# A change to a kernel

A Trainium2 kernel in raw Bass. Each change is traced through the code before it is run; then its result is given, and at the end why.

## The inputs

From the reference program:

~~~python
kernel_name = 'mk_seq_postln_d2_jaxref_r8_c25c16'
~~~

The reference program's inputs, by name, type and shape:

~~~text
L0_attn_x: float32 [8, 256, 128]
L0_attn_Wqkv: float32 [128, 384]
L0_attn_bqkv: float32 [384]
L0_attn_Wproj: float32 [128, 128]
L0_attn_bproj: float32 [128]
L0_ffn_W_exp: float32 [128, 512]
L0_ffn_b_exp: float32 [512]
L0_ffn_up_weights: float32 [9, 256, 2, 2]
L0_ffn_up_bias: float32 [512]
L0_ffn_down_weights: float32 [9, 256, 2, 2]
L0_ffn_W_con: float32 [512, 128]
L0_ffn_b_con: float32 [128]
L0_ffn_down_bias: float32 [128]
L1_attn_Wqa: float32 [128, 64]
L1_attn_Wqb: float32 [64, 128]
L1_attn_Wkva: float32 [128, 32]
L1_attn_Wkvb: float32 [32, 64]
L1_attn_Wout: float32 [128, 128]
L1_attn_bout: float32 [128]
L1_ffn_w_gate: int32 [384, 128]
L1_ffn_w_up: int32 [384, 128]
L1_ffn_w_down: int32 [128, 384]
~~~

## The kernel

This version passes the check below. Parts that the changes do not touch are left out, as marked.

~~~python
import numpy as np
import concourse.bass as bass
from concourse import mybir
from contextlib import ExitStack
NB = 8
T = 256
W = 128
P = 128
H = 16
D = W // H
TOK = NB * T
NT = TOK // P
QT = T // P
HU = 512
HC = HU // P
LOW = 7
HS = 384
SC = HS // P
DEQUANT = float(np.float32(1.0 / 127.0))
QLORA, KVLORA, KVH = 64, 32, 4
FT = 512
NF = TOK // FT
FS = FT // P
EPS = 1e-5
SCALE = float(D) ** -0.5
MASKED = -1e30
BATCHES = 2 * NB
HEADS = BATCHES * H
QUADS = HEADS // 4
STRIPS, GROUPS, STRIP = 4, 4, 32
PARTS, SPREADS = 2, 6
QK_RING, V_RING, E_RING, LN_RING, BANKS = 2, 3, 4, 3, 8
VCOL, VPAD, BLOCK = 32, 264, 32
FAC = 2 ** (LOW + 1) - 2
QUAD, LEAD = 4, 12
AT_MT, HURRY = (-4, 4), BATCHES - 2
AT_QK, AT_QK1, AT_ROPE, AT_HIGH, AT_LOW, AT_SPREAD, AT_CAST = (-44, -36), -48, -36, -32, -28, -24, (-16, -12)
AT_UP0, AT_GELU, AT_DN0, AT_LN0, AT_XT0 = (52, 52, 56, 56), 60, (64, 68), 72, 76
FFN1 = {b: ((40, 40, 48), 64, 68) for b in range(NB, BATCHES)}
FFN1.update({BATCHES - 4: ((40, 40, 52), 60, 68), BATCHES - 3: ((40, 44, 52), 60, 64),
             BATCHES - 2: ((36, 40, 40), 52, 56), BATCHES - 1: ((32, 32, 32), 40, 44)})
SHARED = range(NB, BATCHES - 4)
LATE_GATES = {(BATCHES - 3, 2): HEADS + 4, (BATCHES - 2, 0): HEADS + 8, (BATCHES - 2, 1): HEADS + 12, (BATCHES - 2, 2): HEADS + 12}
BXU, BXD, TURN, JOIN, BV, XB_AT, WF_AT, LATE = (4, 8), 16, 36, 36, 4, 16, 40, 0
AT_XB, AT_XB0 = 36, 88
FINAL = HEADS + 36
STEPS = range(0, FINAL, QUAD)
def batch_at(g, offset, layers=(0, 1)):
    b, rest = divmod(g - offset, H)
    return b if rest == 0 and 0 <= b < BATCHES and b // NB in layers else None
def attention_at(g, offset):
    for b in range(BATCHES):
        if g == H * b + offset + (QUAD if NB <= b < HURRY else 0):
            return b
    return None
def turned_at(g):
    for b in range(BATCHES):
        late = b % 2 == 0 if b < NB else b < BATCHES - 1
        if g == H * b + (AT_LN if b == BATCHES - 1 else AT_XT + QUAD if late else AT_XT):
            return b
    return None
def products_at(g):
    for b in range(BATCHES):
        first = 8 if b < NB and b % 2 == 0 else 12
        if g == H * b + first:
            return 2 * b
    b = attention_at(g, 16)
    return None if b is None else 2 * b + 1
AT_NORM, AT_PROJ, AT_LN, AT_XT = 20, 24, 28, 32
def projected_at(g):
    if g == 0:
        return 2
    for b in range(3, BATCHES):
        if g == H * b + (AT_QK[b % 2] if b < NB else AT_QK1):
            return b
    return None
def values_at(g):
    for b in range(1, BATCHES):
        if g == H * b - (4 if b <= NB else 8):
            return b
    return None
def ups_at(g):
    return [(b, c) for b in FFN1 for c in range(SC) if g == H * b + FFN1[b][0][c]]
def ffn1_at(g, i):
    for b in FFN1:
        if g == H * b + FFN1[b][i]:
            return b
    return None
def shared(i):
    return i // SC + NB in SHARED
def half_at(g, offsets):
    for t in range(2):
        if (b := batch_at(g, offsets[t])) is not None:
            return 2 * b + t
    return None
def order_of(m):
    return QUAD * (m // QUAD) + (m + 2) % QUAD + 1
def tile_at(g, offset):
    n, rest = divmod(g - offset, 2 * H)
    return n if rest == 0 and 0 <= n < NF else None
def block_kernel(nc, x_nat, x_t, wfirst, bfirst, wqk0, wv0, bqk0, bv0, wproj, bproj, u0, d0, fac_u, fac_d, bfw, bup, bcon, bdown,
                 wqa_t, wqb, wkva_t, wkvb, wout, bout, rope_c, rope_s, wi_all, const, causal, out):
    F32, F32R, I32 = mybir.dt.float32, mybir.dt.float32r, mybir.dt.int32
    ALU = mybir.AluOpType
    ACT = mybir.ActivationFunctionType
    AX = mybir.AxisListType
    ctx = ExitStack()
    with ctx:
        def sb(name, shape, dt=F32):
            return ctx.enter_context(nc.sbuf_tensor(name, shape, dt))
        def sem(name):
            return ctx.enter_context(nc.semaphore(name))
        wfirst_sb = sb("wfirst_sb", [P, GROUPS, 2, W])
        bfirst_sb = sb("bfirst_sb", [P, GROUPS, 2])
        wqk_sb = sb("wqk_sb", [P, 2, W])
        bqk_sb = sb("bqk_sb", [P, 2])
        wv_sb = sb("wv_sb", [P, W])
        bv_sb = sb("bv_sb", [P, 1])
        bv_all = sb("bv_all", [P, W])
        wproj_sb = sb("wproj_sb", [P, W])
        bproj_sb = sb("bproj_sb", [P, W])
        u_sb = sb("u_sb", [P, HC, W + 1])
        d_sb = sb("d_sb", [P, HC, W])
        up = [sb(f"up{i}", [P, HC, W + 1]) for i in range(2)]
        down = sb("down", [P, HC, W])
        own = sb("own", [P, HC, W + 1])
        other = sb("other", [P, HC, W + 1])
        room_a, room_c = sb("room_a", [P, 2 * GROUPS * T]), sb("room_c", [P, 4 * HC * FAC])
        def part(room, first, shape):
            size = int(np.prod(shape))
            names = "abcd"[:len(shape)]
            return room[:, first:first + size].rearrange(f"p ({' '.join(names)}) -> p {' '.join(names)}", **dict(zip(names, shape)))
        facs = [part(room_c, i * HC * FAC, [HC, FAC]) for i in range(2)]
        path = [part(room_c, (2 + i) * HC * FAC, [HC, FAC]) for i in range(2)]
        bfw_sb = sb("bfw_sb", [P, 2, 2, 2, HC])
        bup_sb = sb("bup_sb", [P, HC])
        bhid = sb("bhid", [P, HC])
        bcon_sb = sb("bcon_sb", [P, W])
        bdown_sb = sb("bdown_sb", [P, W])
        wup = sb("wup", [P, HU])
        wqa_sb = sb("wqa_sb", [QLORA, W])
        wqb_sb = sb("wqb_sb", [QLORA, W])
        wkva_sb = sb("wkva_sb", [KVLORA, W])
        wkvb_sb = sb("wkvb_sb", [KVLORA, 2 * W])
        wl1 = sb("wl1", [P, 3, W])
        wout_sb = sb("wout_sb", [P, W])
        bout_sb = sb("bout_sb", [P, W])
        ropec_sb = sb("ropec_sb", [P, 2, T])
        ropes_sb = sb("ropes_sb", [P, 2, T])
        wi = sb("wi", [P, 3, HS], I32)
        wf = sb("wf", [P, 3, HS])
        const_sb = sb("const_sb", [P, 3, P])
        id32 = const_sb[:, 0, :]
        mask_sb = sb("mask_sb", [P, T])
        half = sb("half", [P, FS])
        warm = sb("warm", [P, 1])
        xt = sb("xt", [P, TOK])
        xb = sb("xb", [P, NT, W])
        whole = part(room_a, 0, [GROUPS, 2, T])
        qk = sb("qk", [P, 2, T])
        parts = sb("parts", [P, 2, PARTS, 2, T])
        ry = part(room_c, 0, [2, T])
        rs = part(room_c, 2 * T, [2, T])
        spread_qk = sb("spread_qk", [P, GROUPS, 2, T])
        QK = sb("QK", [P, QK_RING, GROUPS, 2, T], F32R)
        V = sb("V", [P, V_RING, 4, VPAD])
        mx = sb("mx", [P, 2, QT, 8])
        mxp = sb("mxp", [P, 2, QT, P], F32R)
        const_r = sb("const_r", [P, 3, P], F32R)
        mt = sb("mt", [P, 2, T], F32R)
        masked_s = part(room_c, 4 * T, [2, T + P])
        E = sb("E", [P, E_RING, 4, 2 * T])
        turned = sb("turned", [P, 2, T])
        idle = turned[:, :, :].rearrange("p t n -> p (t n)")
        rec = sb("rec", [P, 2 * T // BLOCK, 2])
        at = sb("at", [P, 2, T // BLOCK, 2 * D])
        att = sb("att", [P, T])
        NA, N0, N1, NL = [{"r": sb(f"r_{k}", [P, n, W]), "stats": sb(f"stats_{k}", [P, n, 6]), "mv": sb(f"mv_{k}", [P, n, 2]),
                       "ve": sb(f"ve_{k}", [P, n]), "nm": sb(f"nm_{k}", [P, n]), "rstd": sb(f"rstd_{k}", [P, n]),
                       "ln": sb(f"ln_{k}", [P, ring, n, W])}
                      for k, n, ring in (("a", QT, LN_RING), ("f", FS, 2), ("g", QT, 2), ("l", QT, 1))]
        hid0 = part(room_a, 0, [HC, FT])
        hid1 = sb("hid1", [P, 2, SC, T])
        th = sb("th", [P, 2, T])
        gated = part(room_c, 8 * T, [2, T])
        banks = [ctx.enter_context(nc.psum_tensor(f"bank{i}", [P, 512], F32)) for i in range(BANKS)]
        ld = {n: sem(f"ld_{n}") for n in ("x0", "x1", "x", "first", "groups", "qk", "v", "id", "bf", "up", "bv", "bvc", "xb", "proj", "l1", "next", "rope", "gate")}
        v_clean, half_ready = sem("v_clean"), sem("half_ready")
        bv_ready, bproj_ready, xb0_ready, bnext_ready = sem("bv_ready"), sem("bproj_ready"), sem("xb0_ready"), sem("bnext_ready")
        last_ready = sem("last_ready")
        bv_ps = sem("bv_ps")
        idle_ready, first_ps, first_out, first_keys = sem("idle_ready"), sem("first_ps"), sem("first_out"), sem("first_keys")
        path_ready = [sem(f"path_ready{i}") for i in range(2)]
        mid_ready = sem("mid_ready")
        bx_ps, bx_out, bd_ps, bd_out = sem("bx_ps"), sem("bx_out"), sem("bd_ps"), sem("bd_out")
        up_ready, wup_ps, wup_ready, bhid_ready = sem("up_ready"), sem("wup_ps"), sem("wup_ready"), sem("bhid_ready")
        wl1_ps, wl1_ready, wf_ready = sem("wl1_ps"), sem("wl1_ready"), sem("wf_ready")
        pool_chain, dve_chain, act_chain = sem("pool_chain"), sem("dve_chain"), sem("act_chain")
        A = {n: sem(f"a_{n}") for n in (
            "qk_ps", "qk_out", "y_out", "rotated", "high_ready", "low_ready", "qk_ready", "v_ps", "v_ready", "sm_ps", "max_done", "mx_ready", "mt_ps", "mt_ready",
            "st_ps", "exp_done", "masked", "pv_ps", "turned", "rec_ready", "at_ready", "att_ready", "proj_ps",
            "res_done", "var_ready", "ln_ready", "xt_ps", "xt_ready", "xb_ready")}
        F0 = {n: sem(f"f0_{n}") for n in (
            "up_ps", "pre_ready", "hid_ready", "down_ps", "res_done", "var_ready", "ln_ready", "xt_ps", "xt_ready", "xb_ready")}
        F1 = {n: sem(f"f1_{n}") for n in (
            "up_ps", "th_ready", "gated", "product", "hid_ready", "down_ps", "res_done", "var_ready", "ln_ready")}
        spread_in = sem("spread_in")
        const_ready, mxp_clean = sem("const_ready"), sem("mxp_clean")
        swapped = [sem(f"swapped{i}") for i in range(2)]
        stored = [sem(f"stored{i}") for i in range(2)]
        def hidden_done(i):
            return (F1["product"], i + 1) if shared(i) else (F1["hid_ready"], i + 1 - SC * len(SHARED))
        def gate_done(i):
            return (F1["gated"], i + 1) if shared(i) else hidden_done(i)
        g_bank = {}
        block = ctx.enter_context(nc.Block())
        def over_partitions(vec):
            return vec.rearrange("(a n) -> a n", a=1).broadcast_to([P, W])
        def layer(b):
            return b // NB
        def place(m):
            b, h = divmod(m, H)
            return b, h // STRIPS, h % STRIPS
        @block.sync
        def _(sp):
# ... lines 226 to 244 left out
            def spread(b):
                sp.wait_ge(A["low_ready"], b)
                if b > 1:
                    sp.wait_ge(A["qk_ready"], 2 * (b - 1))
                for t in range(PARTS):
                    sp.dma_start(spread_qk[3 * t:P:4, :, :, :], parts[:, b % 2, t, :, :]).then_inc(spread_in, 16)
                for t in range(PARTS):
                    for s in range(2):
                        sp.dma_start(spread_qk[1 + t:P:4, :, s, :], parts[:, b % 2, (s + t) % 2, s, :]).then_inc(spread_in, 16)
# ... lines 254 to 257 left out
            for g in STEPS:
                if (b := batch_at(g, AT_SPREAD)) is not None and b >= 2:
                    spread(b)
                if (b := projected_at(g - QUAD)) is not None and layer(b) == 1:
                    sp.wait_ge(A["y_out"], b - NB + 1)
                    if b > NB:
# ... lines 264 to 278 left out
        def _(pe):
            last_reader = {}
            claimed = [0]
            def take(i, task, semaphore, value):
                if i in last_reader:
                    pe.wait_ge(*last_reader[i])
                last_reader[i] = (semaphore, value)
                g_bank[task] = banks[i]
                return banks[i]
            def claim(task, semaphore, value, g=0):
                i = claimed[0]
                claimed[0] += 1
                if g >= HEADS:
                    return take(i % BANKS, task, semaphore, value)
                assert i < QUAD
                if g + LEAD >= HEADS:
                    return take(QUAD + i, task, semaphore, value)
                if tile_at(g - QUAD, AT_GELU) is None:
                    i = ((0, 2, 3, 1) if g < NB * H else (2, 3, 0, 1))[i]
                return take(QUAD * (g // QUAD % 2) + i, task, semaphore, value)
            def max_scores(m, c):
                b, r, j = place(m)
                rows = slice(STRIP * j, STRIP * (j + 1))
                both = whole[rows, r, :, :] if b == 0 else QK[rows, b % QK_RING, r, :, :]
                if layer(b) == 0:
                    cols, keys = slice(c * T, (c + 1) * T), slice(0, T)
                else:
                    cols, keys = (slice(T, T + P), slice(0, P)) if c == 0 else (slice(0, T), slice(0, T))
                ins = nc.tensor.matmul(g_bank["max", m][:, cols], both[:, 0, c * P:(c + 1) * P], both[:, 1, keys], start=True, stop=True)
                if c == 0:
                    ins.then_inc(A["sm_ps"], 1)
            def exp_scores(m, c):
                b, r, j = place(m)
                rows = slice(STRIP * j, STRIP * (j + 1))
                both = whole[rows, r, :, :] if b == 0 else QK[rows, b % QK_RING, r, :, :]
                q0 = c * P if layer(b) == 1 else 0
                nc.tensor.matmul(g_bank["exp", m][:, c * T:(c + 1) * T - q0], both[:, 1, c * P:(c + 1) * P], both[:, 0, q0:T],
                                 start=(c == 0), stop=False)
            def less_maximum(m):
                b, r, j = place(m)
                rows = slice(STRIP * j, STRIP * (j + 1))
                ones, most = const_r[rows, 1 + r % 2, :], mt[rows, m // 8 % 2, :]
                if layer(b) == 0:
                    ins = nc.tensor.matmul(g_bank["exp", m][:, :].rearrange("p (c t) -> p c t", c=2), ones,
                                           most.unsqueeze(1).broadcast_to([STRIP, 2, T]), start=False, stop=True)
                else:
                    for c in range(2):
                        ins = nc.tensor.matmul(g_bank["exp", m][:, c * T:(c + 1) * T - c * P], ones, most[:, c * P:T],
                                               start=False, stop=(c == 1))
                ins.then_inc(A["st_ps"], 1)
            def banks_for_maxima(maxima, i):
                for m in maxima:
                    take(i % BANKS, ("max", m), A["max_done"], order_of(m))
                    i += 1
                for m in maxima:
                    b, r, j = place(m)
                    if b == 0 and m % QUAD == 2:
                        pe.wait_ge(first_out, 2 * r + 1)
                        if r == 0:
                            pe.wait_ge(first_keys, 1)
                    elif b and m % 8 == 2:
                        pe.wait_ge(A["qk_ready"], 2 * (b - 1) + m % H // 8 + 1)
            def banks_for_exps(exps, i):
                for m in exps:
                    take(i % BANKS, ("exp", m), A["exp_done"], m + 1)
                    i += 1
            def maxima_at_first(maxima, at):
                banks_for_maxima(maxima, at)
                for c in (1, 0):
                    for m in maxima:
                        max_scores(m, c)
            def first_exp_scores():
                banks_for_exps((0, 1), 2)
                for c in range(2):
                    for m in (0, 1):
                        exp_scores(m, c)
            def step_scores(g, at):
                ahead = range(g + LEAD, g + LEAD + QUAD)
                def come_off():
                    if g % 8 == 0:
                        pe.wait_ge(A["mt_ready"], g // 8 + 1)
                    for m in (g, g + 1):
                        less_maximum(m)
# ... lines 362 to 386 left out
            def last_scores(g):
                banks_for_exps(range(g, g + QUAD), 0)
                if g % 8 == 0:
                    pe.wait_ge(A["mt_ready"], g // 8 + 1)
                for long in range(2):
                    for m in range(g, g + QUAD):
                        exp_scores(m, long)
                for m in range(g, g + QUAD):
                    less_maximum(m)
            def project_group(r, i):
                bank = take(i, ("first", r), first_out, 2 * r + 1)
                if r == 0:
                    keys = take(i + 1, "keys", first_keys, 1)
                    pe.wait_ge(ld["x0"], 16)
                    pe.wait_ge(ld["first"], 32)
                elif r == 1:
                    pe.wait_ge(ld["groups"], 16)
                for s in range(2):
                    to = keys if r == 0 and s == 1 else bank
                    ins = nc.tensor.matmul(to[:, s * T:(s + 1) * T], wfirst_sb[:, r, s, :], xt[:, 0:T], start=True, stop=True)
                ins.then_inc(first_ps, 1)
            def turn_maxima(n, bank):
                pe.wait_ge(A["mx_ready"], n + 1)
                if n == 0:
                    pe.wait_ge(const_ready, 1)
                for q in range(QT):
                    ins = nc.tensor.matmul(bank[:, q * P:(q + 1) * P], mxp[:, n % 2, q, :], const_r[:, 0, :], start=True, stop=True)
                ins.then_inc(A["mt_ps"], 1)
            def project(b, bank):
                if layer(b) == 0:
                    if b == 1:
                        pe.wait_ge(ld["x1"], 16)
# ... lines 419 to 421 left out
                elif b % 2 == 0:
                    pe.wait_ge(F0["xt_ready"], (b - NB) // 2 + 1)
                    if b == NB:
                        pe.wait_ge(wl1_ready, 1)
                w = wqk_sb if layer(b) == 0 else wl1
                for s in range(2):
                    ins = nc.tensor.matmul(bank[:, s * T:(s + 1) * T], w[:, s, :], xt[:, (b % NB) * T:(b % NB + 1) * T], start=True, stop=True)
                ins.then_inc(A["qk_ps"], 1)
            def project_values(b, bank):
                if b == 0:
                    pe.wait_ge(ld["v"], 16)
                x0 = (b % NB) * T
                for k in range(QT):
                    ins = nc.tensor.matmul(bank[:, k * P:(k + 1) * P], xt[:, x0 + k * P:x0 + (k + 1) * P],
                                           wv_sb[:, :] if layer(b) == 0 else wl1[:, 2, :], start=True, stop=True)
                ins.then_inc(A["v_ps"], 1)
            def turn_tokens(b, g):
                bank = claim(("xt", b), A["xt_ready"], b + 1, g)
                pe.wait_ge(A["ln_ready"], b + 1)
                for q in range(QT):
                    ins = nc.tensor.transpose(bank[:, q * P:(q + 1) * P], NA["ln"][:, b % LN_RING, q, :], id32[:, :])
                ins.then_inc(A["xt_ps"], 1)
            def project_out(b, g):
                bank = claim(("proj", b), A["res_done"], b + 1, g)
                pe.wait_ge(A["att_ready"], b + 1)
                if b == 0:
                    pe.wait_ge(ld["bv"], 32)
                elif b == NB:
                    pe.wait_ge(ld["next"], 64)
                for q in range(QT):
                    ins = nc.tensor.matmul(bank[:, q * P:(q + 1) * P], att[:, q * P:(q + 1) * P],
                                           (wproj_sb if layer(b) == 0 else wout_sb)[:, :], start=True, stop=True)
                ins.then_inc(A["proj_ps"], 1)
            pe.wait_ge(idle_ready, 1)
# ... lines 456 to 471 left out
            for g in STEPS:
# ... lines 473 to 478 left out
                if (b := projected_at(g)) is not None:
                    semaphore, value = (A["qk_out"], 2 * b) if layer(b) == 0 else (A["y_out"], b - NB + 1)
                    project(b, claim(("qk", b), semaphore, value, g))
                if (b := turned_at(g)) is not None and b < BATCHES - 1:
                    turn_tokens(b, g)
                if attention_at(g, AT_PROJ) == BATCHES - 1:
# ... lines 485 to 496 left out
                            if n == 0:
                                pe.wait_ge(wup_ready, 1)
                        nc.tensor.matmul(bank[:, :], wup[:, c * P:(c + 1) * P], xt[:, n * FT:(n + 1) * FT],
                                         start=True, stop=True).then_inc(F0["up_ps"], 1)
                for b, c in ups_at(g):
                    i = b - NB
                    bank = claim(("up1", i, c), *gate_done(SC * i + c), g)
                    if c == 0:
                        pe.wait_ge(A["xt_ready"], b + 1)
                        if i == 0:
                            pe.wait_ge(wf_ready, 2)
                    for s in range(2):
                        ins = nc.tensor.matmul(bank[:, s * T:(s + 1) * T], wf[:, s, c * P:(c + 1) * P],
                                               xt[:, i * T:(i + 1) * T], start=True, stop=True)
                    ins.then_inc(F1["up_ps"], 1)
                if (b := ffn1_at(g, 1)) is not None:
                    i = b - NB
                    bank = claim(("dn1", i), F1["res_done"], i + 1, g)
                    pe.wait_ge(*hidden_done(SC * i + SC - (2 if b == BATCHES - 1 else 1)))
                    for q in range(QT):
                        for c in range(SC):
                            if q == 0 and c == SC - 1 and b == BATCHES - 1:
                                pe.wait_ge(*hidden_done(SC * i + SC - 1))
                            ins = nc.tensor.matmul(bank[:, q * W:(q + 1) * W], hid1[:, i % 2, c, q * P:(q + 1) * P],
                                                   wf[:, 2, c * W:(c + 1) * W], start=(c == 0), stop=(c == SC - 1))
                    ins.then_inc(F1["down_ps"], 1)
                if turned_at(g) == BATCHES - 1:
                    turn_tokens(BATCHES - 1, g)
                if (b := attention_at(g, AT_PROJ)) is not None and b < BATCHES - 1:
                    project_out(b, g)
                if (b := values_at(g)) is not None:
                    project_values(b, claim(("v", b), A["v_ready"], b + 1, g))
                if (n := half_at(g, AT_MT)):
                    turn_maxima(n, claim(("mt", n), A["mt_ready"], n + 1, g))
                if (n := products_at(g)) is not None:
                    b, t = divmod(n, 2)
                    bank = claim(("pv", n), A["turned"], n + 1, g)
                    if layer(b) == 0:
                        pe.wait_ge(A["exp_done"], 8 * (n + 1))
                    else:
                        pe.wait_ge(A["masked"], 4 * (n - 2 * NB + 1) - (2 if n == 2 * BATCHES - 1 else 0))
                    if t == 0:
                        pe.wait_ge(A["v_ready"], b + 1)
                    for e in range(2):
                        if e == 1 and n == 2 * BATCHES - 1:
                            pe.wait_ge(A["masked"], 4 * (n - 2 * NB + 1))
                        for k in range(QT):
                            q0 = k * P if layer(b) == 1 else 0
                            for j in range(STRIPS):
                                col = VPAD * 2 * k + 256 * e + VCOL * (STRIPS * t + j)
                                values = V[:, b % V_RING, :, :].rearrange("p x c -> p (x c)")[:, col:col + VCOL]
                                ins = nc.tensor.matmul(bank[VCOL * j:VCOL * (j + 1), q0:T], values,
                                                       E[:, (2 * n + e) % E_RING, j, k * T:(k + 1) * T - q0],
                                                       start=(e == 0 and k == 0), stop=(e == 1 and k == QT - 1))
                    ins.then_inc(A["pv_ps"], 1)
                for half_tile in range(2):
                    if (n := tile_at(g, AT_DN0[half_tile])) is not None:
                        bank = claim(("dn0", n, half_tile), F0["res_done"], 2 * n + half_tile + 1, g)
                        if half_tile == 0:
                            pe.wait_ge(F0["hid_ready"], n + 1)
                            if n == 0:
                                pe.wait_ge(bd_out, 1)
                        for i in range(2):
                            for c in range(HC):
                                s = 2 * half_tile + i
                                ins = nc.tensor.matmul(bank[:, i * W:(i + 1) * W], hid0[:, c, s * P:(s + 1) * P], down[:, c, :],
                                                       start=(c == 0), stop=(c == HC - 1))
                        ins.then_inc(F0["down_ps"], 1)
                if g == BV:
                    bank = claim("bv", bproj_ready, 1, g)
                    pe.wait_ge(bv_ready, 1)
                    pe.wait_ge(ld["bv"], 32)
                    nc.tensor.matmul(bank[:, 0:W], bv_all[:, :], wproj_sb[:, :], start=True, stop=True).then_inc(bv_ps, 1)
                if g == JOIN:
                    bank = claim("join", wl1_ready, 1, g)
                    pe.wait_ge(ld["l1"], 64)
                    nc.tensor.matmul(bank[:, 0:W], wqa_sb[:, :], wqb_sb[:, :], start=True, stop=True)
                    nc.tensor.matmul(bank[:, W:3 * W], wkva_sb[:, :], wkvb_sb[:, :], start=True, stop=True).then_inc(wl1_ps, 1)
                for i in range(2):
                    if g == BXU[i]:
                        bank = claim(("bxu", i), bx_out, i + 1, g)
                        pe.wait_ge(path_ready[0], 1)
                        for c in range(2):
                            ins = nc.tensor.matmul(bank[:, c * (W + 1):(c + 1) * (W + 1)], path[0][:, 2 * i + c, FAC - P:FAC],
                                                   u_sb[:, 2 * i + c, :], start=True, stop=True)
                        ins.then_inc(bx_ps, 1)
                if g == BXD:
                    bank = claim("bxd", bd_out, 1, g)
                    pe.wait_ge(path_ready[1], 1)
                    pe.wait_ge(mid_ready, 2)
                    for c in range(HC):
                        ins = nc.tensor.matmul(bank[:, c * W:(c + 1) * W], path[1][:, c, FAC - P:FAC], d_sb[:, c, :],
                                               start=True, stop=True)
                    ins.then_inc(bd_ps, 1)
                if g == TURN:
                    bank = claim("turn", wup_ready, 1, g)
                    pe.wait_ge(up_ready, 2)
                    for c in range(HC):
                        ins = nc.tensor.transpose(bank[:, c * P:(c + 1) * P], up[0][:, c, 0:W], id32[:, :])
                    ins.then_inc(wup_ps, 1)
        @block.scalar
        def _(act):
            act.dma_start(wfirst_sb[:, 0, :, :], wfirst[:, 0, :, :]).then_inc(ld["first"], 16)
            act.dma_start(bfirst_sb[:, :, :], bfirst).then_inc(ld["first"], 16)
            act.dma_start(wfirst_sb[:, 1:GROUPS, :, :], wfirst[:, 1:GROUPS, :, :]).then_inc(ld["groups"], 16)
            act.wait_ge(half_ready, 1)
            act.activation(warm[:, :], half[:, 0:1], ACT.Exp).then_inc(act_chain, 1)
            def copy_group(r):
                act.wait_ge(first_ps, r + 1)
                if r == 0:
                    act.wait_ge(ld["first"], 32)
                for s in range(1 if r == 0 else 2):
                    act.activation(whole[:, r, s, :], g_bank["first", r][:, s * T:(s + 1) * T], ACT.Identity,
                                   bias=bfirst_sb[:, r, s:s + 1]).then_inc(first_out, 1)
            def copy_maxima(n):
                act.wait_ge(A["mt_ps"], n + 1)
                if n >= 2:
                    act.wait_ge(A["st_ps"], 8 * (n - 1))
                act.activation(mt[:, n % 2, :], g_bank["mt", n][:, 0:T], ACT.Copy).then_inc(A["mt_ready"], 1)
            def copy_projection(b):
                act.wait_ge(A["qk_ps"], b)
                if layer(b) == 0:
                    if b > 1:
                        act.wait_ge(A["low_ready"], b - 1)
                    elif b == 1:
                        act.wait_ge(ld["qk"], 32)
                    for s in range(2):
                        act.activation(qk[:, s, :], g_bank["qk", b][:, s * T:(s + 1) * T], ACT.Identity,
                                       bias=bqk_sb[:, s:s + 1]).then_inc(A["qk_out"], 1)
                else:
                    if b > NB:
                        act.wait_ge(A["rotated"], b - NB)
                    act.activation(ry[:, :, :], g_bank["qk", b][:, :].rearrange("p (s t) -> p s t", s=2), ACT.Copy)\
                        .then_inc(A["y_out"], 1)
            def high_parts(b):
                if layer(b) == 0:
                    act.wait_ge(A["qk_out"], 2 * b)
                else:
                    act.wait_ge(A["rotated"], b - NB + 1)
                if b > 2:
                    act.wait_ge(A["qk_ready"], 2 * (b - 2))
                act.activation(parts[:, b % 2, 0, :, :].bitcast(F32R), qk[:, :, :], ACT.Copy).then_inc(A["high_ready"], 1)
            def copy_values(b):
                act.wait_ge(A["v_ps"], b + 1)
                if b >= V_RING:
                    act.wait_ge(A["pv_ps"], 2 * (b - V_RING + 1))
                elif b == 0:
                    act.wait_ge(v_clean, 3)
                values = V[:, b % V_RING, :, 0:256].rearrange("p x (s c) -> p x s c", c=VCOL)[:, :, :, 0:D]
                act.activation(values, g_bank["v", b][:, 0:T].rearrange("p (x s d) -> p x s d", x=4, d=D), ACT.Copy)\
                    .then_inc(A["v_ready"], 1)
            copy_group(0)
            copy_projection(1)
            high_parts(1)
            copy_group(1)
            copy_group(2)
            act.wait_ge(ld["id"], 16)
            act.activation(const_r[:, :, :], const_sb[:, :, :], ACT.Copy).then_inc(const_ready, 1)
            copy_group(3)
            copy_values(0)
            copy_maxima(0)
            for g in STEPS:
                for m in range(g, min(g + QUAD, HEADS)):
                    a, j = divmod(m, QUAD)
                    act.wait_ge(A["st_ps"], m + 1)
                    if a >= E_RING:
                        act.wait_ge(A["pv_ps"], (a - E_RING) // 2 + 1)
                    n = 2 * T if layer(m // H) == 0 else T + P
                    act.activation(E[:, a % E_RING, j, 0:n], g_bank["exp", m][:, 0:n], ACT.Exp, scale=SCALE)\
                        .then_inc(A["exp_done"], 1)
                if (n := half_at(g, AT_CAST)) is not None and layer(n // 2) == 1:
                    b, t = divmod(n, 2)
                    act.wait_ge(spread_in, 16 * SPREADS * b)
                    act.wait_ge(A["st_ps"], H * (b - QK_RING) + 8 * (t + 1))
                    act.activation(QK[:, b % QK_RING, 2 * t:2 * t + 2, :, :], spread_qk[:, 2 * t:2 * t + 2, :, :], ACT.Copy).then_inc(A["qk_ready"], 1)
                if (b := projected_at(g)) is not None:
                    copy_projection(b)
                if (b := turned_at(g)) is not None:
                    act.wait_ge(A["xt_ps"], b + 1)
                    x0 = (b % NB) * T
                    act.activation(xt[:, x0:x0 + T], g_bank["xt", b][:, 0:T], ACT.Copy).then_inc(A["xt_ready"], 1)
                if (n := tile_at(g, AT_XT0)) is not None:
                    act.wait_ge(F0["xt_ps"], n + 1)
                    act.activation(xt[:, n * FT:(n + 1) * FT], g_bank["xt0", n][:, :], ACT.Copy).then_inc(F0["xt_ready"], 1)
                for c in range(HC):
                    if (n := tile_at(g, AT_UP0[c])) is not None:
                        if n == 0 and c == 0:
                            act.wait_ge(bhid_ready, 1)
                        if n and c == 0:
                            act.wait_ge(F0["down_ps"], 2 * n)
                        act.wait_ge(F0["up_ps"], HC * n + c + 1)
                        act.activation(hid0[:, c, :], g_bank["up0", n, c][:, :], ACT.Identity, bias=bhid[:, c:c + 1]).then_inc(F0["pre_ready"], 1)
                for b, c in ups_at(g):
                    i = SC * (b - NB) + c
                    act.wait_ge(F1["up_ps"], i + 1)
                    if shared(i):
                        if c == 0 and b >= NB + 2:
                            act.wait_ge(F1["down_ps"], b - NB - 1)
                        act.activation(hid1[:, b % 2, c, :], g_bank["up1", b - NB, c][:, T:2 * T], ACT.Copy)
                    if i >= 2:
                        act.wait_ge(*gate_done(i - 2))
                    act.activation(th[:, i % 2, :], g_bank["up1", b - NB, c][:, 0:T], ACT.Tanh, scale=0.5)\
                        .then_inc(F1["th_ready"], 1)
                if (b := values_at(g)) is not None:
                    copy_values(b)
                if (n := half_at(g, AT_MT)):
                    copy_maxima(n)
                if (b := projected_at(g)) is not None and layer(b) == 0:
                    high_parts(b)
                if (b := batch_at(g, AT_HIGH, (1,))) is not None:
                    high_parts(b)
                if (n := tile_at(g, AT_GELU)) is not None:
                    act.wait_ge(F0["pre_ready"], HC * (n + 1))
                    act.activation(hid0[:, :, :], hid0[:, :, :], ACT.Gelu).then_inc(F0["hid_ready"], 1)
                if g == JOIN:
                    act.wait_ge(wl1_ps, 1)
                    act.activation(wl1[:, :, :], g_bank["join"][:, 0:3 * W].rearrange("p (s w) -> p s w", s=3), ACT.Copy)\
                        .then_inc(wl1_ready, 1)
                for i in range(2):
                    if g == BXU[i]:
                        act.wait_ge(bx_ps, i + 1)
                        act.activation(up[0][:, 2 * i:2 * i + 2, :],
                                       g_bank["bxu", i][:, 0:2 * (W + 1)].rearrange("p (c w) -> p c w", c=2), ACT.Copy).then_inc(bx_out, 1)
                if g == BXD:
                    act.wait_ge(bd_ps, 1)
                    act.activation(down[:, :, :], g_bank["bxd"][:, :].rearrange("p (c w) -> p c w", c=HC), ACT.Copy).then_inc(bd_out, 1)
                if g == TURN:
                    act.wait_ge(wup_ps, 1)
                    act.activation(wup[:, :], g_bank["turn"][:, :], ACT.Copy).then_inc(wup_ready, 1)
        @block.vector
        def _(dve):
            links = [0]
            def link(ins):
                links[0] += 1
                ins.then_inc(dve_chain, 1)
                dve.wait_ge(dve_chain, links[0])
            def statistics(N, first, n, var_ready):
                for s in range(first, first + n):
                    ins = nc.vector.bn_stats(N["stats"][:, s, :], N["r"][:, s, :])
                link(ins)
                for s in range(first, first + n):
                    ins = nc.vector.bn_aggr(N["mv"][:, s, :], N["stats"][:, s, :])
                ins.then_inc(var_ready, 1)
            nc.vector.memset(idle[:, :], 0.0).then_inc(idle_ready, 1)
            def normalise_last(N, parity, ln_ready):
                for s in range(QT):
                    ins = nc.vector.tensor_scalar(N["ln"][:, parity, s, :], N["r"][:, s, :], N["mv"][:, s, 0:1],
                                                  N["rstd"][:, s:s + 1], ALU.subtract, ALU.mult)
                ins.then_inc(ln_ready, 1)
            nc.vector.memset(V[:, :, :, :], 0.0).then_inc(v_clean, 1)
            dve.wait_ge(v_clean, 1)
            for e in range(2):
                for x in range(2):
                    ones = V[:, :, 2 * x + e, :][:, :, 16 - 7 * e:16 - 7 * e + 8 * VCOL - 15]
                    ins = nc.vector.memset(ones[:, :, 0:8 * VCOL - 15:VCOL], 1.0)
                ins.then_inc(v_clean, 1)
            def maximum(m):
                b, r, j = place(m)
                n = m // 8
                i = 2 * j + r % 2
                at = order_of(m)
                dve.wait_ge(A["sm_ps"], at)
                bank = g_bank["max", m]
                if layer(b) == 0:
                    ins = nc.vector.tensor_reduce(mx[:, n % 2, :, i], bank[:, :].rearrange("p (q k) -> p q k", q=QT),
                                                  AX.X, ALU.max, negate=True)
                else:
                    if at == NB * H + 1:
                        dve.wait_ge(ld["rope"], 48)
                    if at >= NB * H + 3:
                        dve.wait_ge(A["max_done"], at - 2)
                    for q, lo, hi in ((1, 0, T), (0, T, T + P)):
                        ins = nc.vector.tensor_tensor_reduce(
                            out=masked_s[:, at % 2, lo:hi], in0=bank[:, lo:hi], in1=mask_sb[:, T + lo - hi:T], scale=-1.0,
                            scalar=3.0e38, op0=ALU.add, op1=ALU.min, accum_out=mx[:, n % 2, q, i:i + 1])
                ins.then_inc(A["max_done"], 1)
            def part_maxima(n):
                dve.wait_ge(A["max_done"], 8 * (n + 1))
                if n >= 2:
                    dve.wait_ge(A["mt_ps"], n - 1)
                elif n == 0:
                    dve.wait_ge(mxp_clean, 1)
                found = mx[:, n % 2, :, :].rearrange("p q (j r) -> p q j r", r=2)
                high, low = [mxp[:, n % 2, :, :].rearrange("p q (j c) -> p q j c", c=STRIP)[:, :, :, i:2 * PARTS:PARTS] for i in range(PARTS)]
                link(nc.vector.tensor_copy(high, found))
                nc.vector.tensor_tensor(low, found, high.bitcast(F32), ALU.subtract).then_inc(A["mx_ready"], 1)
            def gate(b, c):
                i = SC * (b - NB) + c
                bank = g_bank["up1", b - NB, c]
                dve.wait_ge(F1["th_ready"], i + 1)
                if i >= 2:
                    dve.wait_ge(*hidden_done(i - 2))
                ins = nc.vector.scalar_tensor_tensor(out=gated[:, i % 2, :], in0=th[:, i % 2, :], scalar=1.0,
                                                     in1=bank[:, 0:T], op0=ALU.add, op1=ALU.mult)
                if shared(i):
                    ins.then_inc(F1["gated"], 1)
                    return
                link(ins)
                if c == 0 and b >= NB + 2:
                    dve.wait_ge(F1["down_ps"], b - NB - 1)
                nc.vector.tensor_tensor(hid1[:, b % 2, c, :], bank[:, T:2 * T], gated[:, i % 2, :], ALU.mult)\
                    .then_inc(F1["hid_ready"], 1)
            def step_statistics(g):
                if (b := attention_at(g, AT_PROJ)) is not None:
                    dve.wait_ge(A["res_done"], b + 1)
                    statistics(NA, 0, QT, A["var_ready"])
                for half_tile in range(2):
                    if (n := tile_at(g, AT_DN0[half_tile])) is not None:
                        i = 2 * n + half_tile
                        dve.wait_ge(F0["res_done"], i + 1)
                        statistics(N0, 2 * half_tile, 2, F0["var_ready"])
            dve.wait_ge(first_ps, 1)
            dve.wait_ge(ld["first"], 32)
            nc.vector.tensor_scalar(whole[:, 0, 1, :], g_bank["keys"][:, T:2 * T], bfirst_sb[:, 0, 1:2], None, ALU.add)\
                .then_inc(first_keys, 1)
            for m in range(LEAD):
                maximum(m // QUAD * QUAD + (m + 2) % QUAD)
                if m % 8 == 7:
                    part_maxima(m // 8)
            for g in STEPS:
                for m in (g + LEAD + 2, g + LEAD + 3):
                    if g + LEAD < HEADS:
                        maximum(m)
                if g <= NB * H:
                    step_statistics(g - QUAD)
                for m in (g + LEAD, g + LEAD + 1):
                    if g + LEAD < HEADS:
                        maximum(m)
                if g + LEAD < HEADS and (g + LEAD) % 8 == QUAD:
                    part_maxima((g + LEAD) // 8)
                if g == H * (BATCHES - 1) + AT_LN:
                    b = BATCHES - 1
                    dve.wait_ge(last_ready, 1)
                    dve.wait_ge(A["xt_ps"], b - LN_RING + 1)
                    dve.wait_ge(F1["res_done"], b - NB - LN_RING + 1)
                    normalise_last(NA, b % LN_RING, A["ln_ready"])
                for b, c in ups_at(g):
                    if (b, c) not in LATE_GATES:
                        gate(b, c)
                if (b := ffn1_at(g, 1)) is not None:
                    i = b - NB
                    dve.wait_ge(F1["down_ps"], i + 1)
                    dve.wait_ge(A["ln_ready"], b + 1)
                    if i and b < BATCHES - 1:
                        dve.wait_ge(F1["ln_ready"], i)
                    nc.vector.tensor_tensor((N1 if b < BATCHES - 1 else NL)["r"][:, :, :], g_bank["dn1", i][:, 0:T].rearrange("p (q w) -> p q w", q=QT),
                                            NA["ln"][:, b % LN_RING, :, :], ALU.add).then_inc(F1["res_done"], 1)
                if (b := attention_at(g, AT_PROJ)) is not None:
                    dve.wait_ge(A["proj_ps"], b + 1)
                    if layer(b) == 0 and b % 2 == 0:
                        dve.wait_ge(xb0_ready, b // 2 + 1)
                    if layer(b) == 1 and b % 2 == 0:
                        dve.wait_ge(F0["xb_ready"], (b - NB) // 2 + 1)
                    if b:
# ... lines 851 to 905 left out
        def _(pool):
            links = [0]
            def link(ins):
                links[0] += 1
                ins.then_inc(pool_chain, 1)
                pool.wait_ge(pool_chain, links[0])
            def inverse(N, n):
                link(nc.gpsimd.tensor_scalar(N["ve"][:, :], N["mv"][:, :, 1], 1.0, EPS, ALU.mult, ALU.add))
                return nc.gpsimd.tensor_tensor(N["rstd"][:, :], N["ve"][:, :], half[:, 0:n], ALU.pow)
            def normalise(N, n, parity, ln_ready):
                nc.gpsimd.tensor_scalar(N["nm"][:, :], N["mv"][:, :, 0], -1.0, 0.0, ALU.mult, ALU.add)
                link(inverse(N, n))
                for s in range(n):
                    ins = nc.gpsimd.tensor_scalar(N["ln"][:, parity, s, :], N["r"][:, s, :], N["nm"][:, s:s + 1],
                                                  N["rstd"][:, s:s + 1], ALU.add, ALU.mult)
                ins.then_inc(ln_ready, 1)
# ... lines 922 to 934 left out
            def mix(src, dst, c, stage, n, done):
                def weight(i, chunks=slice(0, HC)):
                    w = bfw_sb[:, c, stage, i, chunks].unsqueeze(2)
                    return w.broadcast_to([P, w.shape[1], n])
                nc.gpsimd.tensor_tensor(own[:, :, 0:n], src, weight(0), ALU.mult)
                pairs = (slice(0, HC, 2), slice(1, HC, 2)) if stage == 0 else (slice(0, 2), slice(2, HC))
                for here, there in (pairs, pairs[::-1]):
                    ins = nc.gpsimd.tensor_tensor(other[:, here, 0:n], src[:, there], weight(1, here), ALU.mult)
                link(ins)
                ins = nc.gpsimd.tensor_tensor(dst, own[:, :, 0:n], other[:, :, 0:n], ALU.add)
                ins.then_inc(done, 1)
            nc.gpsimd.memset(half[:, :], -0.5).then_inc(half_ready, 1)
            nc.gpsimd.memset(mxp[:, :, :, :].bitcast(F32), 0.0).then_inc(mxp_clean, 1)
            def low_parts(b):
                pool.wait_ge(A["high_ready"], b)
                nc.gpsimd.tensor_tensor(parts[:, b % 2, 1, :, :], qk[:, :, :], parts[:, b % 2, 0, :, :], ALU.subtract)\
                    .then_inc(A["low_ready"], 1)
# ... lines 952 to 954 left out
            for g in STEPS:
                if (n := half_at(g, AT_CAST)) is not None and 1 <= n // 2 < NB:
                    b, t = divmod(n, 2)
                    pool.wait_ge(spread_in, 16 * SPREADS * b)
# ... lines 959 to 977 left out
                if g == H * (BATCHES - 1) + AT_LN:
                    pool.wait_ge(A["var_ready"], BATCHES)
                    inverse(NA, QT).then_inc(last_ready, 1)
                if (b := ffn1_at(g, 2)) is not None and b >= HURRY:
                    pool.wait_ge(F1["var_ready"], b - NB + 1)
                    inverse(N1 if b < BATCHES - 1 else NL, QT).then_inc(last_ready, 1)
                for b, c in ups_at(g - QUAD):
                    i = SC * (b - NB) + c
                    if shared(i):
                        pool.wait_ge(F1["gated"], i + 1)
                        nc.gpsimd.tensor_tensor(hid1[:, b % 2, c, :], hid1[:, b % 2, c, :], gated[:, i % 2, :], ALU.mult)\
                            .then_inc(F1["product"], 1)
                if (b := attention_at(g, AT_LN)) is not None and b < BATCHES - 1:
                    if b == 0:
                        pool.wait_ge(half_ready, 1)
# ... lines 993 to 1010 left out
                if (n := tile_at(g, AT_XB0)) is not None:
                    pool.wait_ge(F0["ln_ready"], n + 1)
                    nc.gpsimd.tensor_tensor(xb[:, FS * n:FS * (n + 1), :], N0["ln"][:, n % 2, :, :],
                                            bout_sb[:, :].unsqueeze(1).broadcast_to([P, FS, W]), ALU.add).then_inc(F0["xb_ready"], 1)
                if (b := ffn1_at(g, 2)) is not None and b < HURRY:
                    i = b - NB
                    pool.wait_ge(F1["var_ready"], i + 1)
                    if i >= 2:
                        pool.wait_ge(stored[i % 2], 16 * (i // 2))
                    normalise(N1, QT, i % 2, F1["ln_ready"])
                if (b := batch_at(g, AT_ROPE, (1,))) is not None:
                    if b == NB:
                        pool.wait_ge(ld["rope"], 48)
# ... lines 1024 to 1027 left out
                    nc.gpsimd.tensor_tensor(qk[:, :, :], ry[:, :, :], rs[:, :, :], ALU.add).then_inc(A["rotated"], 1)
                if (b := batch_at(g, AT_LOW)) is not None and b > 1:
                    low_parts(b)
                if (n := tile_at(g, XB_AT)) is not None:
# ... lines 1032 to 1061 left out
def _features():
    j, d, g = np.meshgrid(np.arange(STRIPS), np.concatenate([np.arange(0, D, 2), np.arange(1, D, 2)]), np.arange(GROUPS), indexing="ij")
    return d.ravel(), (STRIPS * g + j).ravel()
def _value_order():
    e, s, j, d = (x.ravel() for x in np.meshgrid(np.arange(2), np.arange(2), np.arange(STRIPS), np.arange(D), indexing="ij"))
    j2, s2, e2, d2 = (x.ravel() for x in np.meshgrid(np.arange(STRIPS), np.arange(2), np.arange(2), np.arange(D), indexing="ij"))
    return (8 * s + 4 * e + j, d), (8 * s2 + 4 * e2 + j2) * D + d2
# ... lines 1069 to 1098 left out
def _pair_layout(up_weights, down_weights):
    f = np.arange(HU)
    out = np.empty((HU, 2, 2, 2), np.float32)
    for i in range(2):
        s = LOW + i
        k, j = (f >> (s + 1) << s) + f % (1 << s), f >> s & 1
        out[:, 0, i, 0], out[:, 0, i, 1] = up_weights[s, k, j, j], up_weights[s, k, j, 1 - j]
        out[:, 1, i, 0], out[:, 1, i, 1] = down_weights[s, k, j, j], down_weights[s, k, 1 - j, j]
    return out.reshape(HC, P, 2, 2, 2).transpose(1, 2, 3, 4, 0)
# ... lines 1108 to 1144 left out
_ORDER = ["x_nat", "x_t", "wfirst", "bfirst", "wqk0", "wv0", "bqk0", "bv0", "wproj", "bproj", "u0", "d0", "fac_u", "fac_d", "bfw", "bup", "bcon",
          "bdown", "wqa_t", "wqb", "wkva_t", "wkvb", "wout", "bout", "rope_c", "rope_s", "wi_all", "const", "causal"]
def kernel(**inputs):
    import concourse.bacc as bacc
    from concourse.bass_utils import run_bass_kernel_spmd
    arrays = _arrays({k: np.asarray(v) for k, v in inputs.items()})
    arrays = {k: np.ascontiguousarray(arrays[k]) for k in _ORDER}
    nc = bacc.Bacc("TRN2", target_bir_lowering=False, num_devices=1)
    args = [nc.dram_tensor(k, v.shape, mybir.dt.from_np(v.dtype), kind="ExternalInput").ap() for k, v in arrays.items()]
    out = nc.dram_tensor("out", (P, NT, W), mybir.dt.float32, kind="ExternalOutput").ap()
    block_kernel(nc, *args, out)
    res = run_bass_kernel_spmd(nc, [arrays], core_ids=[0]).results[0]["out"]
    return res.transpose(1, 0, 2).reshape(NB, T, W)
~~~

## The check

Each version is built for the chip and then run in the instruction-level simulator with its race detector on. The run must end, and the outputs must be finite and agree with the reference within bounds. A version can fail by a data race, a semaphore race, a deadlock, NaN or inf, wrong values, a read of memory that it has not written, or a refusal by the build. The simulator fills memory that was never written with NaN and refuses most reads of bytes that still belong to an earlier tile.

## Change 1, to the kernel above

~~~diff
--- before.py
+++ after.py
@@ -34,12 +34,12 @@
 FAC = 2 ** (LOW + 1) - 2
 QUAD, LEAD = 4, 12
 AT_MT, HURRY = (-4, 4), BATCHES - 2
-AT_QK, AT_QK1, AT_ROPE, AT_HIGH, AT_LOW, AT_SPREAD, AT_CAST = (-44, -36), -48, -36, -32, -28, -24, (-16, -12)
+AT_QK, AT_QK1, AT_ROPE, AT_HIGH, AT_LOW, AT_SPREAD, AT_CAST = (-44, -36), -48, -36, -32, -28, -24, (-20, -16)
 AT_UP0, AT_GELU, AT_DN0, AT_LN0, AT_XT0 = (52, 52, 56, 56), 60, (64, 68), 72, 76
 FFN1 = {b: ((40, 40, 48), 64, 68) for b in range(NB, BATCHES)}
 FFN1.update({BATCHES - 4: ((40, 40, 52), 60, 68), BATCHES - 3: ((40, 44, 52), 60, 64),
              BATCHES - 2: ((36, 40, 40), 52, 56), BATCHES - 1: ((32, 32, 32), 40, 44)})
-SHARED = range(NB, BATCHES - 4)
+SHARED = range(NB, BATCHES - 3)
 LATE_GATES = {(BATCHES - 3, 2): HEADS + 4, (BATCHES - 2, 0): HEADS + 8, (BATCHES - 2, 1): HEADS + 12, (BATCHES - 2, 2): HEADS + 12}
 BXU, BXD, TURN, JOIN, BV, XB_AT, WF_AT, LATE = (4, 8), 16, 36, 36, 4, 16, 40, 0
 AT_XB, AT_XB0 = 36, 88
~~~

### Trace

1. Hunk, line 1: `AT_CAST` goes from (-16, -12) to (-20, -16). It sets the steps at which Pool (layer 0) and ScalarE (layer 1) copy `spread_qk` into `QK` and raise `A["qk_ready"]`. Line 2: `SHARED` goes from range(8, 12) to range(8, 13), so the gating product of batch 12 moves from VectorE to Pool. It touches `hid1`, `gated`, `F1["gated"]`, `F1["product"]` and `F1["hid_ready"]`.

2. Layer-1 casts, middle trip b = 10. ScalarE now casts t=0 at g=140 and t=1 at g=144; `AT_SPREAD` puts the spread at g=136. With `QK_RING` = 2 the waits are `st_ps` >= 16·8+8 = 136 and >= 144. Heads up to 135 and 143 are the subjects of steps 132 and 140, no later than the casts. `spread_in` >= 960 guards the source. Moving earlier overwrites no live QK half.

3. Do both offsets still hit a step for every batch? `STEPS = range(0, FINAL, QUAD)` starts at 0. `batch_at(g, offset)` needs g = 16b + offset. For b=2 this gives 12 and 16; for b=15, 220 and 224. For b=1 it gives -4 and 0. Step -4 does not exist. Before the change b=1 had 0 and 4.

4. Pool at g=0: `half_at(0, AT_CAST)` tries t=0: 0+20 = 20, remainder 4, no. For t=1: 0+16 = 16, b=1, so n=3. The guard `1 <= n // 2 < NB` admits n=3. n=2 is never produced, so the loop's copy of groups 0 and 1 for batch 1 is gone. Lines 952 to 954 before the loop are left out, but the old schedule performed n=2 inside the loop at g=0, and the diff adds nothing there.

5. Consequence for counts. Each cast raises `qk_ready` once; line 959 onward is left out, but the reader's `2 * (b - 1) + m % H // 8 + 1` fixes that convention. For m=18 (step g=4) PE needs 1. Only n=3 supplies it, and n=3 wrote groups 2 and 3. `max_scores(16..19)` then reads `QK[rows, 1, 0]`, which no printed line has written: batch 0 uses `whole`, and slot 1's first user is batch 1. Those bytes hold the simulator's NaN.

6. Does the run get further? For m=26 PE needs `qk_ready` >= 2, at step g=12. The next increment must be n=4 (b=2, t=0), on Pool at g=12. That cast begins with `pool.wait_ge(spread_in, 16 * SPREADS * b)`, that is 192. `spread(1)` gives 6·16 = 96; the other 96 come from `spread(2)`.

7. SP's `spread(2)` at g=8 starts with `sp.wait_ge(A["low_ready"], b)` and, as b > 1, `sp.wait_ge(A["qk_ready"], 2 * (b - 1))`, which is 2. The count is 1. SP waits for Pool's n=4; Pool waits for SP's DMAs. Could another increment break this? ScalarE's casts are limited to layer 1 and start at g = 16·8-20 = 108. ScalarE cannot arrive there while PE stands at m=26, since its exps wait on `st_ps`. The cycle is closed on every schedule.

8. `SHARED`, b=12, i = 12 to 14. `ups_at` gives steps 232, 232, 244; Pool multiplies at 236, 236, 248; the down product is at 252. ScalarE copies the second half into `hid1` before its Tanh on the same bank and waits `F1["down_ps"]` >= 3 for the slot's earlier reader. VectorE raises `gated` after the Tanh; Pool waits `gated` >= i+1, so both operands are written. `hidden_done(14)` asks `product` >= 15, which 5·3 supply. For batch 13, i=15, `hidden_done` asks `hid_ready` >= 15+1-15 = 1, consistent. `gated` reuse at i=15 waits on `hidden_done(13)`, that is `product` >= 14. This part closes.

9. Weighing. The lost cast n=2 is the single cause. First PE takes maxima from unwritten `QK` bytes at g=4, which the simulator holds as NaN; that read alone may be reported. Whether or not the NaN is stopped there, `qk_ready` stays at 1, and SP, Pool and PE wait on one another. The wait cycle holds on every schedule, while a stop at the NaN depends on how the simulator treats an operand. The forecast is a hang, with the unwritten read as the nearest rival.

Verdict before the run: it deadlocks (chance of passing: 3 in 100).

### Result

The version read memory that it had not written, or went out of bounds.

~~~text
RuntimeError: Attempt to read data for sbuf tensor QK (id: 50) accessed memory that's uninitialized
~~~

## Trying a fix

Step 5 found it: the uninitialized bytes of `QK` are slot 1, groups 0 and 1, owed by cast n=2, which the new `AT_CAST` puts at g=-4. A repair must give batch 1 both casts inside `STEPS`; Pool's printed test does so without losing the earlier offsets elsewhere.

~~~diff
--- before.py
+++ after.py
@@ -954,5 +954,5 @@
             paths(0)
             for g in STEPS:
-                if (n := half_at(g, AT_CAST)) is not None and 1 <= n // 2 < NB:
+                if (n := half_at(g, AT_CAST if g > QUAD else (-16, -12))) is not None and 1 <= n // 2 < NB:
                     b, t = divmod(n, 2)
                     pool.wait_ge(spread_in, 16 * SPREADS * b)
~~~

Pool casts n=2 at g=0 and n=3 at g=4, once each, then n=4 at g=12 under the new offsets; the new tuple hits no batch at g=4 or g=8. So `qk_ready` reaches 2, `spread(2)` proceeds and the wait cycle opens. Layer 1 and `SHARED` keep the change. The remaining risk is a left-out guard in Pool's cast body, or a fault in the batch 12 product that the first stop hid; both look small. Chance of passing: 88 in 100.

The patched version passed the check.

The pass bears out the lost copy of batch 1 in the simulator; the patched version was not run on a chip. It is a cure: both halves are written before their readers, and no wait is added. It gives up the earlier step only for n=3, which stays at g=4; batches 2 to 15 and the wider `SHARED` keep the change. The forecast's one raise of `qk_ready` per Pool cast rests on left-out lines. A repair need not put both casts inside `STEPS`: a copy of n=2 ahead of the loop could also serve (not run).

## Why change 1 failed

`half_at` fires only when `g` equals 16b plus the offset, and `STEPS = range(0, FINAL, QUAD)` has no earlier trip to offer. Before the change batch 1 had no slack: its first copy fell on the loop's very first step. A counting wait does not say which half arrived, so a later half's increment can pass it.

The message names no instruction, so the matmuls of `max_scores` are the likely readers. By the code a chip would be harmed too: they would use whatever the slot held, and the waits later close a cycle (not run).

The trace in hindsight. Steps 3 to 5 found the cause and the exact bytes; step 9 chose the wrong outcome. It ranked the hang first because the stop "depends on how the simulator treats an operand". That was left open although the check as given lists "a read of memory that it has not written" as a failure in its own right.

The order was also in the trace's own numbers. The unwritten read stands at step g=4, the blocked wait for `qk_ready` >= 2 at step g=12, both issued by the tensor engine. Nothing in the later cycle holds the read back. Calling the cycle certain "on every schedule" did not make it first.

The hang of steps 6 and 7 follows from the printed waits, if each Pool cast raises `qk_ready` once (those lines are left out), but it was not seen in a run. The patched version lacks it, since both batch 1 casts run. Step 8's numbers recount correctly, and the patched version passes with the wider `SHARED`.

To carry over. When a step offset shared by several batches moves earlier, compute the step of the first batch that needs it against the loop's start, and check that no needed trip falls before it unless code ahead of the loop does its work. If a trip is lost, look for a counting wait that a later trip's increment meets, and place the resulting read ahead of any wait cycle that starts later.
